# A change to a kernel

A Trainium2 kernel in raw Bass for eight cores. Each change is traced through the code before it is run; then its result is given, and at the end why.

## The inputs

From the reference program:

~~~python
kernel_name = 'mk_adaln_d1_jaxref_1024_45a2c3'
~~~

The reference program's inputs, by name, type and shape, before any split over the cores:

~~~text
L0_attn_X: float32 [8, 2048, 1024]
L0_attn_Wq: float32 [1024, 1024]
L0_attn_Wk: float32 [1024, 1024]
L0_attn_Wv: float32 [1024, 1024]
L0_attn_W_G: float32 [1024, 1024]
L0_attn_W_O: float32 [1024, 1024]
L0_ffn_W1: float32 [1024, 4096]
L0_ffn_b1: float32 [4096]
L0_ffn_quantum_phases: float32 [4096]
L0_ffn_quantum_weights_real: float32 [4096]
L0_ffn_quantum_weights_imag: float32 [4096]
L0_ffn_W2: float32 [4096, 1024]
L0_ffn_b2: float32 [1024]
L0_c: float32 [8, 1024]
L0_wmod: float32 [1024, 6144]
~~~

## The kernel

This version passes the check below. Parts that the changes do not touch are left out, as marked.

~~~python
import numpy as np
import ml_dtypes
from contextlib import ExitStack
import concourse.bass as bass
import concourse.mybir as mybir
from concourse.bass_utils import run_bass_kernel_spmd
F32 = mybir.dt.float32
BF16 = mybir.dt.bfloat16
AF = mybir.ActivationFunctionType
ALU = mybir.AluOpType
AX = mybir.AxisListType
S, D, H, DH = 2048, 1024, 8, 128
# ... lines 13 to 38 left out
MODSEG = {"sa": 0, "ca": 1, "ga": 2, "sb": 3, "cb": 4, "gb": 5}
COLUMN = {key: i for i, key in enumerate([(nm, k) for nm in ("ga", "sb", "cb", "gb") for k in range(8)])}
def stream_table():
    slot, nth, behind = [], [], {}
    count, last = [0] * 8, [None] * 8
    for i in range(len(STREAM)):
# ... lines 45 to 47 left out
        if last[s] is not None:
            behind[i] = last[s]
        count[s] += 1
        last[s] = i
    return slot, nth, behind
def row_slot_table():
    place = {}
    for k in range(8):
        place[("ga", k)] = k
        place[("wo", k)] = k if k < 4 else k + 4
    for nm in ("sb", "cb"):
        for k in range(8):
            place[(nm, k)] = (0, 1, 8, 9)[k % 4]
    for k in range(8):
        place[("gb", k)] = (2, 3, 0, 1)[k % 4]
    table, count = {}, [0] * 12
    for key, slot in place.items():
        table[key] = (slot, count[slot])
        count[slot] += 1
    return table
def xres_table():
# ... lines 69 to 80 stand in the diff
    first = len(order)
    for t in range(NT):
        for j in range(16 if t > 0 else 0):
            order.append(("vg", t, j))
        for s in range(8):
            n = 8 * t + s
            order.append(("q", n))
            order.append(("k", n))
            if t > 0:
                order.append(("wo", t - 1, s))
            if t == 0:
                order += [("hT", 1, dk) for dk in HT_STEP[s]]
    for fk in range(32):
        order.append(("w1", 0, fk))
        if 10 <= fk < 18:
            order.append(("wo", 3, fk - 10))
    wide = order.index(("wo", 3, 7)) + 1
    for t in range(NT):
        if t > 0:
            order += [("w1", t, fk) for fk in range(32)]
        if t == 0:
            order += [("w2", 0, m) for m in range(8)]
        else:
            for m in range(8):
                order.append(("w2", t, m))
    table, count = {}, [0] * 8
    for i, key in enumerate(order):
        b = i % 8 if i < first else (i - first) % 3 if i < wide else (i - wide + 3) % 8
# ... lines 109 to 111 left out
def build_program():
    nc = bass.Bass("TRN2", target_bir_lowering=False)
    X_h = nc.dram_tensor("L0_attn_X", [S, D], F32, kind="ExternalInput").ap()
# ... lines 115 to 118 left out
    Wo_h = nc.dram_tensor("L0_attn_W_O", [D, D], F32, kind="ExternalInput").ap()
# ... lines 120 to 124 left out
    wmT_h = nc.dram_tensor("wmod_T", [6 * D, D], F32, kind="ExternalInput").ap()
# ... lines 126 to 129 left out
    x2_h = nc.dram_tensor("x2_scratch", [S, D], F32).ap()
    out_h = nc.dram_tensor("OUT", [S, D], F32, kind="ExternalOutput").ap()
# ... lines 132 to 145 left out
    w2 = [at("w2q0", 81920, [128, 8, 1024], BF16), at("w2q1", 114688, [128, 8, 1024], BF16),
# ... lines 147 to 176 left out
    xres = [at(f"xres{i}", 188416 + 2048 * i if i < 3 else 192512 + 2048 * i, [128, 512]) for i in range(5)]
    quant = at("quant", 188416, [128, 6, 96])
    gb = at("gb", 194560, [128, 1024])
# ... lines 180 to 218 left out
    xr_of, xr_nth = xres_table()
    banks, order = bank_table()
    with ExitStack() as ctx:
        def sem(name):
            return ctx.enter_context(nc.semaphore(name))
        psum = [ctx.enter_context(nc.psum_tensor(f"pb{i}", [128, 512], F32)) for i in range(8)]
# ... lines 225 to 255 left out
        s_v = sem("s_dve_chain")
# ... lines 257 to 266 left out
        s_wqk = [sem(f"s_wqk_head{h}_loaded") for h in range(8)]
        s_w1 = [sem(f"s_w1q{q}_loaded") for q in range(4)]
        s_w2 = [sem(f"s_w2q{q}_loaded") for q in range(4)]
        s_sc = sem("s_scores_mm")
        s_ktp = sem("s_kT_mm")
        s_mask = sem("s_scores_masked")
        s_ktm = sem("s_kT_copied")
        s_kv = sem("s_kv_mm")
        s_m3 = sem("s_m123_ready")
        s_m4 = sem("s_m4_ready")
        s_mb = sem("s_mb_cast")
        s_mp = sem("s_mp_cast")
        s_av = sem("s_av_mm")
        s_gsq = sem("s_gn_squares")
        s_gstd = sem("s_gn_std")
        s_gated = sem("s_gated_ready")
        s_xl = [sem(f"s_xres{i}_loaded") for i in range(5)]
        s_st = [sem(f"s_xres{i}_stored") for i in range(5)]
        s_nmr = sem("s_ln_offset_ready")
        s_l2v = sem("s_ln2_var_ready")
        s_l2s = sem("s_ln2_std_ready")
# ... lines 288 to 293 stand in the diff
        s_gtr = [sem(f"s_gated{i}_transposed") for i in range(3)]
        s_h2 = sem("s_h_modulated_in_place")
        def wait_full(eng, key):
            b, u = banks[key]
            eng.wait_ge(s_full[b], u + 1)
        def wait_copied(eng, key):
            b, u = banks[key]
            eng.wait_ge(s_free[b], u + 1)
        def bank(key):
            return psum[banks[key][0]]
        def sem_full(key):
            return s_full[banks[key][0]]
        def sem_copied(key):
            return s_free[banks[key][0]]
        with nc.Block("blk") as blk:
            @blk.sync
            def _(sync):
                def stored(n):
                    sync.wait_ge(s_st[xr_of[n]], 16 * (xr_nth[n] + 1))
                def issue(key):
                    kind, k = key
                    i = ITEM[key]
                    dst = slots[slot_of[i]]
                    if kind in MODSEG:
                        src = wmT_h[MODSEG[kind] * 1024 + k * 128:MODSEG[kind] * 1024 + (k + 1) * 128, :]
                    elif kind == "x":
                        src = X_h[k * 128:(k + 1) * 128, :]
                    else:
                        for e in (2 * k, 2 * k + 1):
                            stored(e)
                        src = x2_h[k * 128:(k + 1) * 128, :]
                    if i in behind:
                        sync.wait_ge(s_cons, behind[i] + 1)
                    sync.dma_start(dst[:, :], src).then_inc(s_ld[slot_of[i]], 16)
                def res_load(n):
                    e = n % 32
                    rows, cs = slice((e // 2) * 128, (e // 2 + 1) * 128), slice((e % 2) * 512, (e % 2 + 1) * 512)
                    if n >= 32:
                        stored(e)
                        src = x2_h[rows, cs]
                    else:
                        src = X_h[rows, cs]
                    sync.dma_start(xres[xr_of[n]][:, :], src).then_inc(s_xl[xr_of[n]], 16)
                def res_store(n):
                    e = n % 32
                    rows, cs = slice((e // 2) * 128, (e // 2 + 1) * 128), slice((e % 2) * 512, (e % 2 + 1) * 512)
# ... lines 340 to 342 left out
                    else:
                        sync.wait_ge(s_outr, e + 1)
                        dst = out_h[rows, cs]
                    sync.dma_start(dst, xres[xr_of[n]][:, :]).then_inc(s_st[xr_of[n]], 16)
# ... lines 347 to 358 left out
                def transposed(tt):
                    for c in range(4):
                        last = ("x", 4 * tt + c) if tt < 4 else ("x2", 4 * (tt - 4) + c)
                        sync.wait_ge(s_cons, ITEM[last] + 1)
# ... lines 363 to 414 left out
                for g in range(8):
                    if g >= 2:
                        gated_transposed(14 + g)
                    res_store(8 + g)
                    if g % 2 == 0:
                        issue(("x2", g // 2))
                for n in (22, 23):
                    gated_transposed(n)
                wait_full(sync, ("k", 23))
                transposed(4)
                for g in range(8):
                    if g >= 2:
                        gated_transposed(22 + g)
                    res_store(16 + g)
                    if g % 2 == 0:
                        issue(("x2", 4 + g // 2))
                for n in (30, 31):
                    gated_transposed(n)
                for g in range(8):
                    res_store(24 + g)
                for t in range(NT):
# ... lines 436 to 448 stand in the diff
                    for dst, src in ((wq, Wq_h), (wk, Wk_h)):
                        gpsimd.dma_start(dst[:, h, :, :], src[h * 128:(h + 1) * 128, :]
                                         ).then_inc(s_wqk[h], 16)
                def centre_right(k):
                    gpsimd.wait_ge(s_vm, k + 1)
                    gpsimd.tensor_tensor(wv[:, k, 512:1024].rearrange("p (h d) -> p h d", h=4),
                                         wvf[k][:, 512:1024].rearrange("p (h d) -> p h d", h=4),
                                         vmean[:, k, 4:8].unsqueeze(2).to_broadcast([128, 4, 128]),
                                         ALU.add).then_inc(s_wvp, 1)
                def row_load(nm, k):
                    slot, _ = row_of[(nm, k)]
                    if nm in MODSEG:
                        src = wmT_h[MODSEG[nm] * 1024 + k * 128:MODSEG[nm] * 1024 + (k + 1) * 128, :]
                    else:
                        src = Wo_h[k * 128:(k + 1) * 128, :]
                    gpsimd.dma_start(rows[slot][:, :], src).then_inc(s_lr[slot], 16)
                def summed(nm, k):
                    gpsimd.wait_ge(s_col, COLUMN[(nm, k)] + 1)
                def w1_block(q, dk):
                    gpsimd.dma_start(w1[q][:, dk, :],
                                     W1_h[dk * 128:(dk + 1) * 128, q * 1024:(q + 1) * 1024]
                                     ).then_inc(s_w1[q], 16)
                def w2_block(q, f):
                    fk = 8 * q + f
                    gpsimd.dma_start(w2[q][:, f, :], W2_h[fk * 128:(fk + 1) * 128, :]).then_inc(s_w2[q], 16)
# ... lines 474 to 506 left out
                for k in range(2):
                    gpsimd.wait_ge(s_wod, WO_ORDER.index(k) + 1)
# ... lines 509 to 513 left out
                for k in range(2, 4):
                    row_load("sb", k)
                for k in range(4, 8):
                    summed("sb", k - 4)
                    row_load("sb", k)
                for k in range(8):
                    if k == 2:
                        hpre_free(3)
                    summed("sb" if k < 4 else "cb", k + 4 if k < 4 else k - 4)
                    row_load("cb", k)
                wait_full(gpsimd, ("wo", 1, 7))
                for k in range(2):
                    row_load("gb", k)
                for k in range(2, 4):
                    summed("cb", k + 2)
                    row_load("gb", k)
                for k in range(4, 8):
                    summed("gb", k - 4)
                    row_load("gb", k)
                for dk in range(8):
                    wait_full(gpsimd, ("vg", 3, 7 + dk))
# ... lines 535 to 542 stand in the diff
                gpsimd.wait_ge(s_gated, 32)
                for f in range(8):
                    wait_full(gpsimd, ("w1", 0, f + 8))
                    w2_block(0, f)
                for n in (28, 29):
                    gpsimd.wait_ge(s_st[xr_of[n]], 16 * (xr_nth[n] + 1))
                wait_copied(gpsimd, ("wo", 3, 6))
                gpsimd.dma_start(gbb2[:, :], b2_h.to_broadcast([128, D])).then_inc(s_b2, 16)
                gpsimd.wait_ge(s_cons, ITEM[("x2", 7)] + 1)
                for f in range(8):
                    wait_full(gpsimd, ("w1", 0, f + 16))
                    w2_block(1, f)
                wait_full(gpsimd, ("wo", 3, 7))
                for f in range(8):
                    wait_full(gpsimd, ("w1", 0, f + 24))
                    w2_block(2, f)
                for f in range(8):
                    w2_block(3, f)
            @blk.tensor
            def _(tensor):
                pos = [0]
# ... lines 564 to 570 left out
                def transposes_h(tt, dk):
# ... lines 572 to 574 left out
                    for c in range(4):
                        mm = tensor.matmul(p[:, c * 128:(c + 1) * 128], hpre[:, c, dk * 128:(dk + 1) * 128],
                                           id_bf[:, :], start=True, stop=True)
                    mm.then_inc(sem_full(("hT", tt, dk)), 1)
                def first_transposes():
                    p = [take(("hT", 0, dk)) for dk in range(8)]
                    for c in range(4):
                        tensor.wait_ge(s_x0n, c + 1)
                        for dk in range(8):
                            mm = tensor.matmul(p[dk][:, c * 128:(c + 1) * 128],
                                               hpre[:, c, dk * 128:(dk + 1) * 128],
                                               id_bf[:, :], start=True, stop=True)
                            if c == 3:
                                mm.then_inc(sem_full(("hT", 0, dk)), 1)
                def first_g():
                    p = [take(("vg", 0, j)) for j in range(8)]
                    for dk in range(8):
                        tensor.wait_ge(s_hc, dk + 1)
                        tensor.wait_ge(s_wg[dk], 16)
                        for j in range(8):
                            _, half, c = vg_kind(0, j)
                            tensor.matmul(p[j][:, :], hT1[:, dk, c * 128:(c + 1) * 128],
                                          wg[:, dk, half * 512:(half + 1) * 512], start=(dk == 0), stop=False)
                    for dk in range(6):
                        tensor.wait_ge(s_sab, dk + 1)
                        for j in range(8):
                            half = vg_kind(0, j)[1]
                            tensor.matmul(p[j][:, :], sa_b[:, dk, :], wg[:, dk, half * 512:(half + 1) * 512],
                                          start=False, stop=False)
                    tensor.wait_ge(s_sab, 8)
                    for j in range(8):
                        half = vg_kind(0, j)[1]
                        for dk in (6, 7):
                            mm = tensor.matmul(p[j][:, :], sa_b[:, dk, :], wg[:, dk, half * 512:(half + 1) * 512],
                                               start=False, stop=(dk == 7))
                        mm.then_inc(sem_full(("vg", 0, j)), 1)
                def first_v():
                    p = {}
                    for dk in range(8):
# ... lines 614 to 619 left out
                        for j in range(8, 16):
                            _, half, c = vg_kind(0, j)
                            if dk == 0:
                                p[j] = take(("vg", 0, j))
                            mm = tensor.matmul(p[j][:, :], hT0[:, dk, c * 128:(c + 1) * 128],
                                               wv[:, dk, half * 512:(half + 1) * 512],
                                               start=(dk == 0), stop=(dk == 7))
                            if dk == 7:
                                mm.then_inc(sem_full(("vg", 0, j)), 1)
                def gate_rows(i):
# ... lines 630 to 633 left out
                    for half in range(2):
                        tensor.matmul(psum[3 + half][:, :], ones[:, :], diag[i][:, 4 * half:4 * half + 4, :],
                                      start=True, stop=True).then_inc(s_rowf, 1)
                def vg(t, j):
                    w, half, c = vg_kind(t, j)
                    p = take(("vg", t, j))
                    wt = wv if w == "v" else wg
                    for dk in range(8):
# ... lines 642 to 646 left out
                        mm = tensor.matmul(p[:, :], hT_of(t)[:, dk, c * 128:(c + 1) * 128],
                                           wt[:, dk, half * 512:(half + 1) * 512],
                                           start=(dk == 0), stop=(dk == 7))
                    mm.then_inc(sem_full(("vg", t, j)), 1)
                def proj(name, wt, n):
# ... lines 652 to 655 left out
                    for dk in range(8):
                        mm = tensor.matmul(p[:, :], wt[:, h, dk, :], hT_of(t)[:, dk, :],
                                           start=(dk == 0), stop=(dk == 7))
                    mm.then_inc(sem_full((name, n)), 1)
                def skt(n):
# ... lines 661 to 670 left out
                    for c in range(4):
                        mm = tensor.matmul(psum[3][:, c * 128:(c + 1) * 128], k[:, c, :], q[:, c, :],
                                           start=True, stop=True)
                    mm.then_inc(s_sc, 1)
                    if n > 0:
                        tensor.wait_ge(s_ktm, n)
                    for c in range(4):
                        mm = tensor.matmul(psum[4][:, c * 128:(c + 1) * 128], k[:, c, :], id_bf[:, :],
                                           start=True, stop=True)
                    mm.then_inc(s_ktp, 1)
                moved = [0]
                def gt(n):
                    tensor.wait_ge(s_gated, n + 1)
                    if moved[0] > 0:
                        tensor.wait_ge(s_gtc, moved[0])
                    moved[0] += 1
                    last = min(n + 2, 8 * (n // 8) + (6 if n % 8 == 4 else 7))
                    if n < 24:
                        tensor.wait_ge(s_m4, last + 1)
                    else:
                        tensor.wait_ge(s_m3, last + 1)
                    for c in range(4):
                        mm = tensor.matmul(psum[5][:, c * 128:(c + 1) * 128], gated[n % 3][:, c, :], id_bf[:, :],
                                           start=True, stop=True)
                    mm.then_inc(s_gtp, 1)
                def kv(n):
# ... lines 697 to 708 left out
                    for c in range(4 if n < 24 else 3):
                        mm = tensor.matmul(psum[5][:, c * 128:(c + 1) * 128], ktm[n % 2][:, c, :],
                                           v_sb[:, c, h * 128:(h + 1) * 128], start=True, stop=True)
                    mm.then_inc(s_kv, 1)
                def av(n):
# ... lines 714 to 721 left out
                    for c in range(4):
                        out = p[:, c * 128:(c + 1) * 128]
                        cross = t > 0 or c > 0
                        mm = tensor.matmul(out, abuf[n % 2][:, c, :], v_sb[:, c, h * 128:(h + 1) * 128],
                                           start=True, stop=not cross)
                        if cross:
                            st = mp[:, h, :] if c == 0 else mb[:, c - 1, :]
                            mm = tensor.matmul(out, qring[n % 3][:, c, :], st, start=False, stop=True)
                    mm.then_inc(s_av, 1)
                def out_proj(t, g):
                    c, half = g // 2, g % 2
                    p = take(("wo", t, g))
                    if g == 0:
                        if 8 * t in GT_BY_PE:
                            tensor.wait_ge(s_gtc, GT_BY_PE.index(8 * t + 7) + 1)
                        else:
                            for i in range(3):
                                tensor.wait_ge(s_gtr[i], 16 * len([n for n in GT_BY_DMA
                                                                   if n % 3 == i and n < 8 * t + 8]))
                        if t == 0:
                            tensor.wait_ge(s_wod, 8)
                    for h in range(8):
                        mm = tensor.matmul(p[:, :], gT[t % 2][:, h, c * 128:(c + 1) * 128],
                                           wo[:, h, half * 512:(half + 1) * 512],
                                           start=(h == 0), stop=(h == 7))
                    mm.then_inc(sem_full(("wo", t, g)), 1)
                def tail(t, j):
                    n0 = 8 * t
                    if j == 0:
                        skt(n0 + 7)
                        if t == 3:
                            av(n0 + 6)
                        if n0 in GT_BY_PE:
                            gt(n0 + 4)
                    elif j == 1:
                        if t < 3:
                            av(n0 + 6)
# ... lines 759 to 771 stand in the diff
                tensor.wait_ge(s_ones, 1)
                for half in range(2):
                    tensor.matmul(psum[6 + half][:, :], ones[0:1, :], c_row[:, half * 512:(half + 1) * 512],
                                  start=True, stop=True).then_inc(s_crm, 1)
                tensor.wait_ge(s_id, 16)
                tensor.wait_ge(s_silu, 2)
                first_transposes()
                first_g()
                first_v()
                for t in range(NT):
                    for j in range(16 if t > 0 else 0):
                        tail(t - 1, j)
                        if t == 1 and j == 11:
                            gate_rows(0)
                        vg(t, j)
                    for s in range(8):
                        n = 8 * t + s
                        proj("q", wq, n)
                        if s >= 2 and t > 0:
                            av(n - 2)
                        if s >= 1:
                            skt(n - 1)
                        if s >= 4 and n in GT_BY_PE:
                            gt(n - 4)
# ... lines 796 to 802 left out
                        for dk in HT_STEP[s] if t == 0 else []:
                            transposes_h(1, dk)
                for t in range(NT):
                    for fk in range(32):
# ... lines 807 to 814 left out
                        for dk in range(8):
                            if fk == 0:
                                tensor.wait_ge(s_h2, 8 * (t + 2) + dk + 1)
                            mm = tensor.matmul(p[:, :], w1[q][:, dk, f * 128:(f + 1) * 128], hT0[:, dk, :],
                                               start=(dk == 0), stop=(dk == 7))
                        mm.then_inc(sem_full(("w1", t, fk)), 1)
                        if t == 0 and 10 <= fk < 18:
                            out_proj(3, fk - 10)
                            if fk == 17:
                                tensor.wait_ge(s_mask, 32)
                                tensor.wait_ge(s_ktm, 32)
                                tensor.wait_ge(s_m3, 32)
                                tensor.wait_ge(s_gtc, len(GT_BY_PE))
                                tensor.wait_ge(s_gated, 32)
                                tensor.wait_ge(s_rowc, 4)
                    if t == 0:
                        down = []
                        for q in (0, 1):
                            tensor.wait_ge(s_w2[q], 128)
                            tensor.wait_ge(s_act, 8 * q + 8)
                            for m in range(8):
                                if q == 0:
                                    down.append(take(("w2", 0, m)))
                                w2_part(down[m], m, range(8 * q, 8 * q + 8), q == 0, False)
                        for m in range(8):
                            for q in (2, 3):
                                if m == 0:
                                    tensor.wait_ge(s_w2[q], 128)
                                    tensor.wait_ge(s_act, 8 * q + 8)
                                mm = w2_part(down[m], m, range(8 * q, 8 * q + 8), False, q == 3)
                            mm.then_inc(sem_full(("w2", 0, m)), 1)
# ... lines 846 to 851 stand in the diff
                                mm = w2_part(p, m, range(8 * q, 8 * q + 8), q == 0, q == 3)
                            mm.then_inc(sem_full(("w2", t, m)), 1)
                assert pos[0] == len(order) and moved[0] == len(GT_BY_PE)
            @blk.scalar
            def _(scalar):
                def hT_copy(tt, dk):
                    key = ("hT", tt, dk)
                    wait_full(scalar, key)
                    scalar.activation(hT_of(tt)[:, dk, :], bank(key)[:, :], AF.Identity,
                                      bias=sa_c[:, dk:dk + 1], scale=ca_c[:, dk:dk + 1]
                                      ).then_inc(sem_copied(key), 1)
                def modulate(tt, dk):
                    sc, bi = (ca_c, sa_c) if tt < 4 else (cb_c, sb_c)
                    if dk == 0:
                        for c in range(4):
                            scalar.wait_ge(s_tr[c], 16 * (tt - 1))
                        if tt == 4:
                            scalar.wait_ge(s_bcol, 1)
                    scalar.activation(hT_of(tt)[:, dk, :], hT_of(tt)[:, dk, :], AF.Identity,
                                      bias=bi[:, dk:dk + 1], scale=sc[:, dk:dk + 1]).then_inc(s_h2, 1)
                def first_scale(dk):
# ... lines 873 to 887 left out
                def gate_copy(i, dst):
                    for half in range(2):
                        scalar.wait_ge(s_rowf, 2 * i + half + 1)
                        scalar.activation(dst[:, half * 512:(half + 1) * 512], psum[3 + half][:, :], AF.Copy
                                          ).then_inc(s_rowc, 1)
                def vg_copy(t, j):
                    w, half, c = vg_kind(t, j)
# ... lines 895 to 899 left out
                    scalar.activation(dst[:, c, half * 512:(half + 1) * 512], bank(key)[:, :],
                                      AF.Copy if w == "v" else AF.Silu).then_inc(sem_copied(key), 1)
                def k_copy(n):
                    key = ("k", n)
                    wait_full(scalar, key)
                    scalar.activation(kring[n % 2][:, :, :], bank(key)[:, :], AF.Copy
                                      ).then_inc(sem_copied(key), 1)
                def gt_copy(n):
                    scalar.wait_ge(s_gtp, GT_BY_PE.index(n) + 1)
                    scalar.activation(gT[(n // 8) % 2][:, n % 8, :], psum[5][:, :], AF.Copy).then_inc(s_gtc, 1)
# ... lines 910 to 933 left out
                def ln_std(b):
                    scalar.wait_ge(s_lnv, b)
                    scalar.activation(stdA[:, :], mvA[:, :, 1], AF.Sqrt, bias=cols[:, 8:9]
                                      ).then_inc(s_lns, 1)
# ... lines 938 to 940 left out
                                      bias=cols[:, 8:9]).then_inc(s_l2s, 1)
                def tail_before(t, j):
                    n0 = 8 * t
                    if j == 0:
                        ktm_copy(n0 + 7)
                        if t == 3:
                            squares(n0 + 6)
                        if n0 in GT_BY_PE:
                            gt_copy(n0 + 4)
                        if t >= 1:
                            ln2_std(t - 1)
                    elif j == 1:
                        if t < 3:
                            squares(n0 + 6)
                            m4_cast(n0 + 6)
                        else:
                            m_cast(n0 + 7)
                    elif j == 3:
                        squares(n0 + 7)
                        if t < 3:
                            m4_cast(n0 + 7)
# ... lines 962 to 969 stand in the diff
                scalar.dma_start(vecs[:, :], vec_h).then_inc(s_vecs, 16)
                scalar.dma_start(keep[:, :], cst_h["keep"]).then_inc(s_keep, 16)
                for half in range(2):
                    scalar.wait_ge(s_crm, half + 1)
                    scalar.activation(silu_r[:, half * 512:(half + 1) * 512], psum[6 + half][:, :], AF.Silu
                                      ).then_inc(s_silu, 1)
                scalar.wait_ge(s_cols, 16)
                for c in range(4):
                    scalar.wait_ge(s_x0v, c + 1)
                    scalar.activation(stdA[:, c:c + 1], mvA[:, c, 1:2], AF.Sqrt, bias=cols[:, 8:9]
                                      ).then_inc(s_x0s, 1)
                for dk in range(8):
                    wait_full(scalar, ("hT", 0, dk))
                    scalar.activation(hT0[:, dk, :], bank(("hT", 0, dk))[:, :], AF.Copy
                                      ).then_inc(sem_copied(("hT", 0, dk)), 1)
                for dk in range(8):
                    first_scale(dk)
                    if dk == 2:
                        scalar.wait_ge(s_qarg, 1)
                        scalar.activation(quant[:, 4, 0:64], quant[:, 2, 0:64], AF.Sin).then_inc(s_qsin, 1)
                        scalar.activation(dummy[:, 0:1], cols[:, 0:1], AF.Silu)
                for dk in range(8):
                    first_modulate(dk)
                for j in range(8):
                    vg_copy(0, j)
                for k in range(1, 8):
                    centre_left(k)
                for t in range(NT):
                    for j in range(16) if t > 0 else range(12, 16):
                        if t > 0:
                            tail_before(t - 1, j)
                        if t == 1 and j == 11:
                            gate_copy(0, ga)
                        vg_copy(t, j)
                        if t > 0:
                            tail_behind(t - 1, j)
                        if t == 1 and j == 14:
                            ln_std(2)
                        if t == 2 and j == 9:
                            ln_std(3)
                    for s in range(8):
# ... lines 1011 to 1016 stand in the diff
                            k_copy(n)
                        if s >= 2:
                            squares(n - 2)
                            if t < 3:
                                m4_cast(n - 2)
                        if t > 0:
# ... lines 1023 to 1031 stand in the diff
                                scalar.activation(hpre[:, c, :], slots[slot_of[ITEM[("x", 4 + c)]]][:, :],
                                                  AF.Identity, bias=nmrA[:, c:c + 1], scale=rstdA[:, c:c + 1]
                                                  ).then_inc(s_cons, 1)
                        if t == 0:
                            for dk in HT_STEP[s]:
                                hT_copy(1, dk)
                        else:
                            for dk in MOD_STEP[s]:
                                modulate(t + 1, dk)
                for t in range(NT):
                    for fk in range(32):
                        key, n = ("w1", t, fk), 32 * t + fk
                        if t == 0:
                            tail_before(3, fk)
                        if t == 0 and fk == 9:
                            gate_copy(1, gb)
                        wait_full(scalar, key)
                        if n >= 2:
                            wait_copied(scalar, ("w1", (n - 2) // 32, (n - 2) % 32))
                        scalar.activation(u_b[n % 2][:, :], bank(key)[:, :], AF.Sin,
                                          bias=be_c[:, fk:fk + 1], scale=0.1).then_inc(s_sin, 1)
# ... lines 1053 to 1060 left out
            def _(vector):
                chained = [0]
                def after(inst):
                    chained[0] += 1
                    inst.then_inc(s_v, 1)
                    vector.wait_ge(s_v, chained[0])
# ... lines 1067 to 1070 left out
                def quantum_args():
# ... lines 1072 to 1075 left out
                    after(vector.scalar_tensor_tensor(x[:, 64:96], b1, 0.1, th, ALU.mult, ALU.add))
                    after(vector.tensor_scalar(k, x, float(1.0 / np.pi), MAGIC, ALU.mult, ALU.add))
                    after(vector.tensor_scalar(k, k, MAGIC, None, ALU.subtract))
                    after(vector.scalar_tensor_tensor(r, k, -PI_HI, x, ALU.mult, ALU.add))
                    after(vector.scalar_tensor_tensor(r, k, -PI_LO, r, ALU.mult, ALU.add))
                    vector.sem_inc(s_qarg, 1)
                def quantum_signs():
                    k, r, p, sg = [quant[:, i, :] for i in (1, 2, 3, 5)]
                    after(vector.tensor_scalar(p, k, 0.5, MAGIC, ALU.mult, ALU.add))
                    after(vector.tensor_scalar(p, p, MAGIC, None, ALU.subtract))
                    after(vector.scalar_tensor_tensor(p, p, -2.0, k, ALU.mult, ALU.add))
                    after(vector.scalar_tensor_tensor(p, p, -2.0, p, ALU.mult, ALU.mult))
                    after(vector.tensor_scalar(sg, p, 1.0, None, ALU.add))
                    vector.tensor_copy(be_c[:, :], r[:, 64:96])
                def quantum_amplitude():
# ... lines 1091 to 1093 left out
                    after(vector.tensor_mul(sc[:, 0:64], sc[:, 0:64], sg[:, 0:64]))
                    vector.tensor_mul(sc[:, 0:32], sc[:, 0:32], wi)
                    after(vector.tensor_mul(sc[:, 32:64], sc[:, 32:64], wr))
                    after(vector.tensor_add(sc[:, 0:32], sc[:, 0:32], sc[:, 32:64]))
                    after(vector.scalar_tensor_tensor(sc[:, 0:32], sc[:, 0:32], 0.1, wi, ALU.mult, ALU.mult))
                    after(vector.tensor_mul(ap_c[:, :], sc[:, 0:32], sg[:, 64:96]))
                    vector.sem_inc(s_qdone, 1)
                def ln_stats(srcs, part=range(4)):
# ... lines 1102 to 1107 left out
                    after(op)
# ... lines 1109 to 1111 left out
                def ln_normalise(b, srcs, used, part=range(4)):
                    if 0 in part:
                        vector.wait_ge(s_lns, b)
                        after(vector.reciprocal(rstdA[:, :], stdA[:, :]))
# ... lines 1116 to 1122 left out
                def ln2_reciprocal(t):
                    vector.wait_ge(s_l2s, t + 1)
                    after(vector.reciprocal(rstd2[:, 4 * t:4 * t + 4], std2[:, 4 * t:4 * t + 4]))
# ... lines 1126 to 1131 left out
                def first_stats(c):
                    vector.wait_ge(s_x0[c], 16)
                    vector.bn_stats(st6[:, c, 0, :], x0[c][:, 0:512])
                    after(vector.bn_stats(st6[:, c, 1, :], x0[c][:, 512:1024]))
                    after(vector.bn_aggr(mvA[:, c, :], st6[:, c, :, :]))
                    vector.sem_inc(s_x0v, 1)
                def first_normalise(c):
                    vector.wait_ge(s_x0s, c + 1)
                    after(vector.reciprocal(rstdA[:, c:c + 1], stdA[:, c:c + 1]))
# ... lines 1141 to 1163 left out
                def clamp_column(nm, col, dg):
                    vector.wait_ge(s_col, COLUMN[(nm, 7)] + 1)
                    after(vector.tensor_scalar(sgn_c[:, :], col[:, :], 0.0, 0.5, ALU.is_ge, ALU.subtract))
                    after(vector.scalar_tensor_tensor(col[:, :], col[:, :], 2.0, sgn_c[:, :], ALU.mult, ALU.mult))
                    after(vector.tensor_scalar(col[:, :], col[:, :], 0.25, 2.0, ALU.max, ALU.mult))
                    after(vector.tensor_mul(col[:, :], sgn_c[:, :], col[:, :]))
# ... lines 1170 to 1174 left out
                def wv_means(k):
                    mean = vmean[:, k, :]
                    vector.wait_ge(s_wvf[k], 16)
                    after(vector.tensor_reduce(mean, wvf[k][:, :].rearrange("p (h d) -> p h d", h=8),
# ... lines 1179 to 1186 left out
                def first_v_copy(j):
                    key = ("vg", 0, j)
                    _, half, c = vg_kind(0, j)
                    wait_full(vector, key)
                    vector.tensor_copy(v_sb[:, c, half * 512:(half + 1) * 512], bank(key)[:, :]
                                       ).then_inc(sem_copied(key), 1)
                def q_copy(n):
                    key = ("q", n)
                    wait_full(vector, key)
                    vector.tensor_copy(qring[n % 3][:, :, :],
                                       bank(key)[:, :].rearrange("p (c d) -> p c d", c=4)
# ... lines 1198 to 1205 left out
                def states(n):
# ... lines 1207 to 1213 left out
                    for c in range(4 if t < 3 else 3):
# ... lines 1215 to 1218 left out
                        else:
                            src = mst[:, h, :] if c == 0 else ch[:, c - 1, :]
                            op = vector.scalar_tensor_tensor(dst, src, GAMMA_C[h], kv, ALU.mult, ALU.add)
                        if c < 2:
                            after(op)
# ... lines 1224 to 1229 left out
                def gate(n):
                    h = n % 8
                    vector.wait_ge(s_gstd, n + 1)
                    after(vector.reciprocal(grs[:, n % 2, :], gstd[:, n % 2, :]))
                    if n >= 3 and n - 3 in GT_BY_PE:
                        vector.wait_ge(s_gtp, GT_BY_PE.index(n - 3) + 1)
# ... lines 1236 to 1245 left out
                def residual(t, g):
                    key, n = ("wo", t, g), 8 * t + g
                    xr = xres[xr_of[n]]
                    wait_full(vector, key)
                    vector.wait_ge(s_xl[xr_of[n]], 16 * (xr_nth[n] + 1))
                    vector.tensor_add(xr[:, :], bank(key)[:, :], xr[:, :]).then_inc(sem_copied(key), 1)
                    wait_copied(vector, key)
                    op = vector.bn_stats(st6w[:, g % 2, :], xr[:, :])
                    if g % 2 == 1:
                        after(op)
                        vector.bn_aggr(mv2[:, 4 * t + g // 2, :], st6w[:, :, :]).then_inc(s_l2v, 1)
                def tail(t, j):
                    n0 = 8 * t
                    if j == 0:
                        mask(n0 + 7)
                        if t >= 1:
                            ln2_reciprocal(t - 1)
                    elif j == 1:
                        states(n0 + 7)
                        gate(n0 + 6)
                    elif j == 3:
                        gate(n0 + 7)
# ... lines 1268 to 1295 left out
                for t in range(NT):
                    for j in range(16 if t > 0 else 0):
# ... lines 1298 to 1320 left out
                        if t == 3 and j == 6:
# ... lines 1322 to 1328 left out
                            for k in range(4):
                                mod_column("gb", k, gb_c)
                    for s in range(8):
# ... lines 1332 to 1354 left out
                        if t == 3 and s in (0, 1, 3, 5):
                            mod_column("gb", 4 + (s + 1) // 2, gb_c)
                for t in range(NT):
                    if t == 2:
                        ln2_reciprocal(3)
                    for fk in range(32):
# ... lines 1361 to 1363 left out
                        tb = t_b[n % 2]
# ... lines 1365 to 1367 left out
                        vector.scalar_tensor_tensor(tb[:, :], u_b[n % 2][:, :], ap_c[:, fk:fk + 1],
                                                    bank(key)[:, :], ALU.mult, ALU.add
                                                    ).then_inc(sem_copied(key), 1)
                        wait_copied(vector, key)
                        vector.tensor_scalar(act[:, fk, :], tb[:, :], b1_c[:, fk:fk + 1], 0.0,
                                             ALU.add, ALU.max).then_inc(s_act, 1)
                        if t == 0 and 10 <= fk < 18:
                            residual(3, fk - 10)
                        if t == 0 and fk == 4:
                            clamp_column("gb", gb_c, diag[1])
                        if t == 0 and 5 <= fk < 9:
                            ln2_normalise(1, fk - 5)
                        if t == 0 and fk == 27:
                            vector.wait_ge(s_b2, 16)
                            vector.wait_ge(s_rowc, 4)
                            vector.tensor_mul(gbb2[:, :], gbb2[:, :], gb[:, :]).then_inc(s_gbb2, 1)
                        if 1 <= t < 3 and fk in (20, 22, 24, 26):
                            ln2_normalise(t + 1, (fk - 20) // 2)
                    for m in range(8):
                        key, e = ("w2", t, m), 8 * t + m
                        n, cs = 32 + e, slice((m % 2) * 512, (m % 2 + 1) * 512)
                        tb, xr = t_b[m % 2], xres[xr_of[n]]
                        if e == 0:
# ... lines 1391 to 1396 stand in the diff
                        vector.tensor_add(xr[:, :], xr[:, :], tb[:, :]).then_inc(s_outr, 1)
    return nc
_CACHED = {}
def kernel(**inputs):
    nc = _CACHED.get("nc")
    if nc is None:
        nc = build_program()
        _CACHED["nc"] = nc
    cst = host_constants()
    def f32(k):
        return np.ascontiguousarray(np.asarray(inputs[k]))
    def columns(a, n):
        return np.asarray(a).reshape(n, 128).T
    X, Cc = f32("L0_attn_X"), f32("L0_c")
    base = {}
    for k in ["L0_attn_Wv", "L0_attn_W_G", "L0_attn_W_O", "L0_ffn_W1", "L0_ffn_W2"]:
        base[k] = f32(k)
    for k in ["Wq", "Wk"]:
        w = f32("L0_attn_" + k).reshape(8, 128, 8, 128).transpose(2, 1, 0, 3)
        base[k + "_by_head"] = np.ascontiguousarray(w).reshape(D, D)
    wm = f32("L0_wmod").reshape(D, 6, D)
# ... lines 1418 to 1432 left out
~~~

## The check

Each version is built for the chip and then run in the instruction-level simulator with its race detector on. The run must end, and the outputs must be finite and agree with the reference within bounds. A version can fail by a data race, a semaphore race, a deadlock, NaN or inf, wrong values, a read of memory that it has not written, or a refusal by the build. The simulator fills memory that was never written with NaN and refuses most reads of bytes that still belong to an earlier tile.

## Change 1, to the kernel above

~~~diff
--- before.py
+++ after.py
@@ -69,12 +69,13 @@
     place = [n % 5 if n < 32 else (n - 32) % 3 for n in range(64)]
     return place, [place[:n].count(place[n]) for n in range(64)]
 GT_BY_PE = [n for n in range(32) if n // 8 in (0, 3)]
+GT_TAIL = [(3, 5, 7), (), (), (4, 6, 8)]
 GT_BY_DMA = [n for n in range(32) if n not in GT_BY_PE]
 WO_ORDER = (4, 5, 0, 1, 2, 3, 6, 7)
 def vg_kind(t, j):
     first, second = ("g", "v") if t == 0 else ("v", "g")
     return (first if j < 8 else second), (j % 8) // 4, j % 4
-HT_STEP = [[], [], [], [], [0], [1, 2], [3, 4], [5, 6, 7]]
+HT_STEP = [[], [], [], [], [], [0, 1], [2, 3, 4], [5, 6, 7]]
 MOD_STEP = [[], [], [0], [1], [2, 3], [4], [5, 6], [7]]
 def bank_table():
     order = [("hT", 0, dk) for dk in range(8)] + [("vg", 0, j) for j in range(16)]
@@ -288,6 +289,7 @@
         s_sin = sem("s_sin_ready")
         s_act = sem("s_act_ready")
         s_outr = sem("s_out_ready")
+        s_half = sem("s_last_tile_left_half_mm")
         s_tr = [sem(f"s_hpre{c}_transposed") for c in range(4)]
         s_gtp = sem("s_gated_transposed_mm")
         s_gtc = sem("s_gated_transposed_copied")
@@ -436,13 +438,18 @@
                     if 1 <= t < 3:
                         for c in range(4):
                             issue(("x2", 4 * t + 4 + c))
-                    for m in range(8):
+                    for m in range(8 if t < 3 else 7):
                         if t < 3 and m == 0:
                             wait_full(sync, ("w1", t, 31))
                             transposed(5 + t)
                         res_store(32 + 8 * t + m)
-                for n in range(61, 64):
+                for i in range(2):
+                    sync.wait_ge(s_outr, 32 + i)
+                    sync.dma_start(out_h[1920:2048, 512 + 256 * i:768 + 256 * i],
+                                   xres[xr_of[63]][:, 256 * i:256 * i + 256]).then_inc(s_st[xr_of[63]], 16)
+                for n in (61, 62):
                     stored(n)
+                sync.wait_ge(s_st[xr_of[63]], 16 * (xr_nth[63] + 2))
             @blk.gpsimd
             def _(gpsimd):
                 def head_weights(h):
@@ -535,8 +542,8 @@
                     w1_block(0, dk)
                 for h in range(8):
                     wait_full(gpsimd, ("q", 24 + h))
-                    w1_block(1, h)
-                    w1_block(2, h)
+                    for b in (2 * h, 2 * h + 1):
+                        w1_block(1 + b // 8, b % 8)
                 for h in range(8):
                     wait_full(gpsimd, ("w1", 0, h) if h > 0 else ("k", 31))
                     w1_block(3, h)
@@ -759,13 +766,13 @@
                         kv(n0 + 7)
                     elif j == 3:
                         av(n0 + 7)
-                    if j in (3, 5, 7) and n0 in GT_BY_PE:
-                        gt(n0 + 4 + j // 2)
-                def w2_part(p, m, fks, first, last):
+                    if j in GT_TAIL[t]:
+                        gt(n0 + 5 + GT_TAIL[t].index(j))
+                def w2_part(p, m, fks, first, last, lo=0, hi=512):
                     c, half = m // 2, m % 2
                     for fk in fks:
-                        mm = tensor.matmul(p[:, :], act[:, fk, c * 128:(c + 1) * 128],
-                                           w2[fk // 8][:, fk % 8, half * 512:(half + 1) * 512],
+                        mm = tensor.matmul(p[:, lo:hi], act[:, fk, c * 128:(c + 1) * 128],
+                                           w2[fk // 8][:, fk % 8, half * 512 + lo:half * 512 + hi],
                                            start=(first and fk == fks[0]), stop=(last and fk == fks[-1]))
                     return mm
                 tensor.wait_ge(s_crow, 16)
@@ -846,6 +853,11 @@
                     else:
                         for m in range(8):
                             p = take(("w2", t, m))
+                            if t == 3 and m == 7:
+                                wait_copied(tensor, ("w2", 3, 0))
+                                w2_part(bank(("w2", 3, 0)), m, range(32), True, True, 0, 256).then_inc(s_half, 1)
+                                w2_part(p, m, range(32), True, True, 256, 512).then_inc(sem_full(("w2", t, m)), 1)
+                                continue
                             for q in range(4):
                                 if m == 0:
                                     tensor.wait_ge(s_act, 32 * t + 8 * q + 8)
@@ -962,8 +974,8 @@
                 def tail_behind(t, j):
                     if j == 1 and t < 3:
                         m_cast(8 * t + 7)
-                    if j in (3, 5, 7) and 8 * t in GT_BY_PE:
-                        gt_copy(8 * t + 4 + j // 2)
+                    if j in GT_TAIL[t]:
+                        gt_copy(8 * t + 5 + GT_TAIL[t].index(j))
                 scalar.dma_start(c_row[:, :], c_h).then_inc(s_crow, 16)
                 scalar.dma_start(cols[:, :], cst_h["cols"]).then_inc(s_cols, 16)
                 scalar.dma_start(id_bf[:, :], cst_h["id_bf"]).then_inc(s_id, 16)
@@ -1011,6 +1023,8 @@
                         n = 8 * t + s
                         if s >= 1:
                             ktm_copy(n - 1)
+                        if t == 0 and s == 3:
+                            ln_std(1)
                         if s >= 4 and n in GT_BY_PE:
                             gt_copy(n - 4)
                         if t == 0:
@@ -1023,9 +1037,7 @@
                             k_copy(n)
                         if s >= 1:
                             m_cast(n - 1)
-                        if t == 0 and s == 2:
-                            ln_std(1)
-                        if t == 0 and s == 3:
+                        if t == 0 and s == 4:
                             scalar.wait_ge(s_nmr, 1)
                             scalar.wait_ge(s_cons, ITEM[("x", 5)] + 1)
                             for c in (2, 3):
@@ -1391,6 +1403,18 @@
                             vector.wait_ge(s_gbb2, 1)
                         vector.wait_ge(s_xl[xr_of[n]], 16 * (xr_nth[n] + 1))
                         after(vector.tensor_add(xr[:, :], xr[:, :], gbb2[:, cs]))
+                        if e == 31:
+                            for i in range(2):
+                                ps = slice(256 * i, 256 * i + 256)
+                                if i == 0:
+                                    vector.wait_ge(s_half, 1)
+                                else:
+                                    wait_full(vector, key)
+                                src = bank(("w2", 3, 0) if i == 0 else key)
+                                after(vector.tensor_mul(tb[:, ps], src[:, ps],
+                                                        gb[:, 512 + 256 * i:768 + 256 * i]))
+                                vector.tensor_add(xr[:, ps], xr[:, ps], tb[:, ps]).then_inc(s_outr, 1)
+                            continue
                         wait_full(vector, key)
                         vector.tensor_mul(tb[:, :], bank(key)[:, :], gb[:, cs]).then_inc(sem_copied(key), 1)
                         wait_copied(vector, key)
~~~

### Trace

1. Hunks in diff order.
 - `GT_TAIL` is new: trips for `gt`/`gt_copy` in `tail` and `tail_behind`, PSUM bank 5.
 - `HT_STEP` changes the order of hT tiles of tile 1 in `bank_table`, the tensor loop and the scalar loop.
 - One semaphore, `s_half`, is added.
 - Sync: item 63 is stored as two 256-column halves of `xres[xr_of[63]]`, with new final waits.
 - GpSimd: the order of the `w1[1]` and `w1[2]` blocks changes.
 - Tensor: `GT_TAIL` is used, `w2_part` gets `lo, hi`, and the last down-projection tile is split over the banks of `("w2",3,0)` and `("w2",3,7)`.
 - Scalar: `GT_TAIL` is used, `ln_std(1)` moves from s=2 to s=3, and the hpre write for c=2,3 moves from s=3 to s=4.
 - Vector: the last tile (e=31) is processed in two halves.

2. `GT_TAIL`. For t=0 the old index `n0 + 4 + j//2` at j=3,5,7 gives 5, 6, 7, and the new `n0+5+index` gives the same. For t=1,2 the tuples are empty, as tiles 1 and 2 go by DMA. For t=3, gt(29), gt(30), gt(31) move from fk=3,5,7 to fk=4,6,8. Is `psum[5]` still safe? kv(31) is at j=1, before all three; gt(29) has last = min(31, 31) = 31 and waits `s_m3` ≥ 32, so kv(31) has been consumed. Each gt also waits `s_gtc` for the copy before it.

3. Can the later trips hang? gate(31), at vector j=3, waits for the transpose of 28, issued at j=0, so it does not need the moved ones. At fk=8 the tensor waits for 15 copies; the 15th, gt_copy(30), belongs to `tail_behind(3,6)`. `out_proj(3,0)` at fk=10 waits for 16, and the 16th belongs to `tail_behind(3,8)`. The scalar needs only w1(0,8) full and the vector's release of w1(0,6) before that, neither behind `out_proj`. The lines that call `tail(3, fk)` and `tail_behind(3, fk)` are left out; `tail_before(3, fk)` is printed for every fk of t=0. This closes subject to those lines.

4. `HT_STEP`. The total stays at eight entries, so banks after them are unchanged. The new sequence is q5,k5,h0,h1,q6,k6,h2,h3,h4,q7,k7,h5,h6,h7, on banks 0–2. A take needs the tile three places earlier copied: h1 needs q5, q6 needs k5, k6 needs h0, h2 needs h1, h3 needs q6, h4 needs k6, q7 needs h2, k7 needs h3, h5 needs h4, h7 needs k7. At s=6 the scalar does `k_copy(6)` before its squares and casts, so h4 can start; then `hT_copy` 2, 3, 4 free q7, k7 and h5. No ring closes.

5. `ln_std(1)` now follows `ktm_copy(2)`. Could the vector wait on `s_lns` while `ktm_copy(2)` needs the vector? The vector's place for `ln_normalise(1)` is left out. `ktm_copy(2)` needs skt(2), after proj q3, whose bank was released by `k_copy(1)`. skt(2) needs q and k of 2 and release of banks 3 and 4 by item 1. The old position already came after `m_cast(1)`, so the vector's work for that cast came ahead of its wait. No printed dependence of `ktm_copy(2)` lies behind `s_lns`.

6. The hpre write for c=2,3 is at s=4, after `m_cast(3)`, and still waits `s_nmr` and `s_cons` ≥ ITEM[("x",5)]+1. The increment order on `s_cons` is kept on the scalar side. The first transposes are now at s=5 on both engines, so the writes precede `hT_copy(1,0)` in scalar order and the tensor is not asked for hpre earlier. The waits inside `transposes_h` are left out but belong to the tile, not the step.

7. `w1` order. Old: after q(24+h), block h of `w1[1]` and `w1[2]`. New: h=0 loads `w1[1]` blocks 0,1; h=3 loads 6,7; h=4 loads `w1[2]` blocks 0,1; h=7 loads 6,7. Is some block written over live data? A block is 1024 bf16, 2048 B, the size of one head of wq (8 × 128 bf16), so a quarter may lie over wq by head. If `w1[2]` does, block b waits for q(28 + b//2), and b ≤ 4 + b//2 holds for b=0..7 (7 ≤ 7 at the end). If `w1[1]` did, block 1 would be written after q(24) only, over head 1 still needed by q(25).

8. Which of the two? The addresses of `w1` and wq are left out. The printed waits show `w1[0]` starting after vg(3,7), the last reader of wv, and `w1[3]` starting after k31, the last reader of wk. The order of freeing is wv, wg, wq, wk, which fits `w1[1]` over wg (dead after vg(3,15), before q24) and `w1[2]` over wq. That is an inference, and it remains the chief risk. Each quarter still gets 8 × 16 on `s_w1[q]`.

9. The split tile, tensor side. After `wide` come w1(0,18..31), 14 entries, then 8+40+40+32, so ("w2",3,0) is at offset 134: bank 137 % 8 = 1; ("w2",3,7) is in bank 0. `wait_copied(tensor, ("w2", 3, 0))` orders the write after the vector's read of bank 1. Both chains run fk=0..31 with start at 0 and stop at 31. The Trainium skill says on its PSUM page that `first_mm` clears the bits of the whole bank; the chains are in different banks, so neither disturbs the other. Columns: c=3, half=1, giving weights 512–767 and 768–1023, both 256 wide and inside one bank.

10. Vector side. For i=0 it waits `s_half` ≥ 1 and reads bank 1 columns 0:256 while the tensor writes bank 0, so there is no collision. For i=1 it waits the full of bank 0 and reads 256:512. Gate columns are 512:768 and 768:1024, equal to cs for m=7. `after` separates the multiply from the add that reads `tb`, and the earlier `after` covers the gbb2 add into xr. `s_free` of bank 0 gets no last increment; no printed wait asks for it.

11. Sync side. `s_outr` is 31 after e=30, then 32 and 33, matching `32 + i`. The first DMA reads xres columns 0:256 while the vector writes 256:512: disjoint bytes. e=31 gives rows 1920:2048 and columns 512:1024, as written. Slot of 63 is 31 % 3 = 1; earlier uses are 7 (1,6,…,31) plus 10 (33,…,60), so nth = 17 and the total is 16·19 = 16·(17+2), the wait given. The DMA page warns that two DMAs in flight may fill an intermediate count, but only the full total is awaited here. Items 61 and 62 are on slots 2 and 0, awaited by `stored`. No later load needs `res_store(63)`, though lines 347 to 358 are left out.

12. Weighing: the split tile closes by `wait_copied(tensor, ("w2", 3, 0))`, `s_half` and the 16·19 count; the moved scalar work closes without a cycle. The riskiest access is the DMA into `w1[1]` two blocks per head, where a data race would follow only from an overlay of `w1[1]` on wq, against the freeing order shown by the waits. The forecast is that the version passes.

Verdict before the run: it passes the check (chance of passing: 80 in 100).

### Result

The version passed the check.

## Why change 1 passed

A near version failed with a data race:

~~~text
PsumBankConflict: PSUM bank conflict (core 0): DVE READ(pb0) and the earlier PE WRITE(pb0) both use PSUM bank 0, partitions 0-31, and nothing orders them: the earlier instruction is PE instruction #4171 and engine DVE is only synchronized with PE instructions through #4150.
Prior Instruction I-6007 :  PE Matmult out=[dt.float32@pb0_set+256:[[512, 128], [1, 256]]] in=[dt.bfloat16@w2q2_63_set+4864:[[8192, 128], [1, 256]], dt.bfloat16@act_65_set+10624:[[16384, 128], [1, 128]]] start_tensor_calc=False stop_tensor_calc=False tile_size=(128, 128) tile_position=(0, 0) 
[cut]
~~~

From that version to this one:

~~~diff
--- before.py
+++ after.py
@@ -855,5 +855,6 @@
                             p = take(("w2", t, m))
                             if t == 3 and m == 7:
-                                w2_part(p, m, range(32), True, True, 0, 256).then_inc(s_half, 1)
+                                wait_copied(tensor, ("w2", 3, 0))
+                                w2_part(bank(("w2", 3, 0)), m, range(32), True, True, 0, 256).then_inc(s_half, 1)
                                 w2_part(p, m, range(32), True, True, 256, 512).then_inc(sem_full(("w2", t, m)), 1)
                                 continue
@@ -1023,4 +1024,6 @@
                         if s >= 1:
                             ktm_copy(n - 1)
+                        if t == 0 and s == 3:
+                            ln_std(1)
                         if s >= 4 and n in GT_BY_PE:
                             gt_copy(n - 4)
@@ -1035,6 +1038,4 @@
                         if s >= 1:
                             m_cast(n - 1)
-                        if t == 0 and s == 2:
-                            ln_std(1)
                         if t == 0 and s == 4:
                             scalar.wait_ge(s_nmr, 1)
@@ -1410,5 +1411,6 @@
                                 else:
                                     wait_full(vector, key)
-                                after(vector.tensor_mul(tb[:, ps], bank(key)[:, ps],
+                                src = bank(("w2", 3, 0) if i == 0 else key)
+                                after(vector.tensor_mul(tb[:, ps], src[:, ps],
                                                         gb[:, 512 + 256 * i:768 + 256 * i]))
                                 vector.tensor_add(xr[:, ps], xr[:, ps], tb[:, ps]).then_inc(s_outr, 1)
~~~

The easiest place to break is the split last tile. The vector reads the left half while the tensor is still filling the right half, so the two must be in different PSUM banks.

By the printed bank rule, `("w2", 3, 0)` sits at offset 134, (134 + 3) % 8 = bank 1, and `("w2", 3, 7)` at offset 141, bank 0. The line `w2_part(bank(("w2", 3, 0)), m, range(32), True, True, 0, 256)` puts the left half in bank 1. `wait_copied(tensor, ("w2", 3, 0))` first lets the vector finish reading the old tile, and `src` follows the move.

The near version wrote both halves to `p`, bank 0. `s_half` ordered the vector only behind the left chain. The message gives a DVE READ(pb0), likely the i = 0 `tensor_mul`, synchronized through #4150, against PE #4171. That matmul writes `pb0_set+256` from `w2q2` offset 4864 = 4·1024 + 768, so fk = 20, the 21st matmul of the right half, and 4150 + 21 = 4171.

The rule comes from the message and the PSUM page: two engines may not touch one bank and quadrant at once, and disjoint columns do not help. The page also has the chip raising `PSUM_COLLISION`; the near version on a chip is not run.

The trace in hindsight. The forecast was right. Steps 9 and 10 decided it: the left half in bank 1, the right in bank 0, and the tensor held by `wait_copied`. Recounted and agreeing: offset 134, banks 1 and 0, 7 + 10 = 17 earlier uses of the slot and the total 16·19, and 15 copies at fk = 8.

Step 8 guessed which quarter lies over wq, because the addresses are left out; the pass settles only that the simulator saw no race there. Step 3 rested on left-out calls of `tail(3, fk)` and `tail_behind(3, fk)`, and step 5 on the left-out place of `ln_normalise(1)`; the pass settles that neither hangs.

To carry over. When a PSUM tile is split so that one engine reads the first part while TensorE writes the rest, compute the bank of each part, since disjoint columns of one bank still conflict. If a part is moved to an older tile's bank, check the wait for that tile's last read.
